# A change to a kernel

A Trainium2 kernel in raw Bass. Each change is traced through the code before it is run; then its result is given, and at the end why.

## The inputs

From the reference program:

~~~python
kernel_name = 'mk_decoder_preln_d1_seqx_r2_3ebc81'
~~~

The reference program's inputs, by name, type and shape:

~~~text
x: float32 [4, 2048, 512]
ctx_1024: float32 [4, 77, 512]
L0_attn_log_dt: float32 [64]
L0_attn_log_Lambda_real: float32 [64]
L0_attn_Lambda_imag: float32 [64]
L0_attn_V: complex64 [64, 64]
L0_attn_Vinv: complex64 [64, 64]
L0_xattn_Wq: float32 [512, 512]
L0_xattn_Wk: float32 [512, 512]
L0_xattn_Wv: float32 [512, 512]
L0_xattn_Wo: float32 [512, 512]
L0_ffn_W_exp: float32 [512, 2048]
L0_ffn_b_exp: float32 [2048]
L0_ffn_up_weights: float32 [11, 1024, 2, 2]
L0_ffn_up_bias: float32 [2048]
L0_ffn_down_weights: float32 [11, 1024, 2, 2]
L0_ffn_W_con: float32 [2048, 512]
L0_ffn_b_con: float32 [512]
L0_ffn_down_bias: float32 [512]
~~~

## The kernel

This version passes the check below. Parts that the changes do not touch are left out, as marked.

~~~python
import concourse.bass as bass
from concourse import mybir
from contextlib import ExitStack
import math
def decoder_layer(nc, x, ctxT, log_dt, log_re, lam_im, vt, vinv, wqT, wkT, wvT, woT, wexpT, bexp, upbias,
                  lo_up, lo_dn, hi_up, hi_dn, wcon, bcon, dbias, ident_in, out):
    F32, F32R, I32 = mybir.dt.float32, mybir.dt.float32r, mybir.dt.int32
    ALU = mybir.AluOpType
    ACT = mybir.ActivationFunctionType
    AX = mybir.AxisListType
    P = 128
    NB, S, D = x.shape
    HS = vt.shape[0]
    L = ctxT.shape[2] // x.shape[0]
# ... lines 15 to 17 left out
    KC = D // P
    HPC = P // HD
    CK = HPC * L
    LP = L + L % 2
# ... lines 22 to 24 left out
    CKP = 2 * P + KU
    VW = [2 * HD, HPC * HD, HPC * HD]
    V_AT = [0, VW[0], VW[0] + VW[1], sum(VW)]
    assert 2 * L <= P + L and 2 * P < CK <= 2 * P + KB
    MC = HID // P
    LOS = 7
    HIS = 4
    LOW = lo_up.shape[1]
    GT = 512
    LG = P // MC
    XS = 5
    STAGES = 8
    T = GT // P
    NG = NB * S // GT
# ... lines 39 to 48 left out
    x_g = x.rearrange("t (g p) d -> g p t d", p=P)
    x1_d = nc.dram_tensor("x1_scratch", [NB * S, D], F32).ap()
    x2_d = nc.dram_tensor("x2_scratch", [NB * S, D], F32).ap()
    x1_st = x1_d.rearrange("(t g p) d -> g p t d", t=NB, p=P)
# ... lines 53 to 55 left out
    kt_d = nc.dram_tensor("kt_scratch", [2, P, KC, NB * L], F32).ap()
    VT = -(-NB * L // P)
    v_rows = [min(P, NB * L - P * i) for i in range(VT)]
    v_d = nc.dram_tensor("v_scratch", [2, NB * L, D], F32).ap()
# ... lines 60 to 67 left out
    WB, RING, GR = 2, 7, 4
    wup_d = nc.dram_tensor("wup_scratch", [P, UNITS, 2, HW], F32).ap()
    wdn_d = nc.dram_tensor("wdn_scratch", [P, UNITS, 2, HW], F32).ap()
    raw = lambda a: a.bitcast(F32)
    rows = lambda w: w.rearrange("(k p) n -> p k n", p=P)
    base = -(-nc.sbuf_base // 64) * 64
    class Region:
        def __init__(self, at):
            self.at = at
        def put(self, name, shape, dt):
            size = 4 * math.prod(shape[1:])
            t = nc.alloc_sbuf_tensor_at(name, shape, dt, offset=self.at)
            self.at += -(-size // 32) * 32
            return t
# ... lines 82 to 99 left out
    xa = r1.put("xa", [P, XS, T, D], F32)
    wa_at = r1.at
    xu = r1.put("xu", [P, MC, D], F32)
    yg = nc.alloc_sbuf_tensor_at("yg", [P, MC, D], F32, offset=wa_at)
    mq_up_at = r1.at
# ... lines 105 to 111 left out
    rh = r1.put("rh", [P, NB * HS], F32R)
    rl = r1.put("rl", [P, NB * HS], F32R)
    wb_at = r1.at
    xg = r1.put("xg", [P, MC, D], F32)
    yd = nc.alloc_sbuf_tensor_at("yd", [P, MC, D], F32, offset=wb_at)
    wgd_at = r1.at
    wgd = r1.put("wgd", [P, LOW], F32)
    wgu_at = r1.at
    wgu = r1.put("wgu", [P, LOW], F32)
# ... lines 121 to 124 left out
    stage = [nc.alloc_sbuf_tensor_at(f"stage{i}", [P, D], F32, offset=at) for i, at in enumerate(stage_at)]
    paths = [r1.put(n, [P, MC, MC], F32) for n in ("path_up", "path_dn")]
    be = r1.put("be", [P, MC], F32)
    ubs = r1.put("ubs", [P, MC], F32)
    bg = r1.put("bg", [P, MC], F32)
    ubg = r1.put("ubg", [P, MC], F32)
    bits = r1.put("bits", [P, HIS, 2], F32)
    same = r1.put("same", [P, LG], F32)
    sel, tree = [], []
    for m, n in enumerate(("up", "dn")):
# ... lines 135 to 142 stand in the diff
    rs = Region(wb_at)
    wk = rs.put("wk", [P, KC, D], F32)
    wv = rs.put("wv", [P, KC, D], F32)
    vsh = rs.put("vsh", [P, VT, D], F32R)
    vsl = rs.put("vsl", [P, VT, D], F32R)
    assert rs.at <= wgd_at
    half_at = lambda t, i: xt1_at + 4 * KC * GT * (2 * t + i)
    hw = [nc.alloc_sbuf_tensor_at(n, [P, MC, HIS, MC // 2, 2, 2], F32, offset=at) for n, at in (("hw_up", mq_up_at), ("hw_dn", mq_dn_at))]
    rt = Region(half_at(1, 1))
    sm = rt.put("sm", [HS, 32], F32)
    vt_s = rt.put("vt_s", [HS, HS, 2], F32)
    vi_s = rt.put("vi_s", [HS, HS, 2], F32)
    vr, vi, avr, avi, avn, t0, t1 = (rt.put(n, [HS, HS], F32) for n in ("vr", "vi", "avr", "avi", "avn", "t0", "t1"))
    ur2, ui2, un2 = (rt.put(n, [HS, 2, HS], F32) for n in ("ur2", "ui2", "un2"))
    wr2 = [rt.put(f"wr2_{k}", [HS, 2 * HS], F32) for k in range(NB - 1)]
    wi2 = [rt.put(f"wi2_{k}", [HS, 2 * HS], F32) for k in range(NB - 1)]
    assert rt.at <= half_at(1, 1) + 4 * KC * GT
# ... lines 160 to 163 left out
    wq_raw = nc.alloc_sbuf_tensor_at("wq_raw", [P, KC, D], F32, offset=r2.at)
# ... lines 165 to 172 left out
    assert r2.at <= xt1_at
# ... lines 174 to 182 left out
    wo_raw = nc.alloc_sbuf_tensor_at("wo_raw", [P, KC, D], F32, offset=r2.at)
# ... lines 184 to 192 left out
    assert r2.at <= nc.sbuf_usable_end
# ... lines 194 to 196 left out
    assert prep.at <= gap_end
    r3 = Region(free_first)
    X = r3.put("X", [P, 2 * T, D], F32)
# ... lines 200 to 205 left out
    assert len(spots) >= 2 * PROD
    xth, xtl = [], []
    for i, o in enumerate((0, 3, 1, 2, 6, 5, 4)):
        xth.append((o, nc.alloc_sbuf_tensor_at(f"xth{o}", [P, 2, GT], F32R, offset=spots[2 * i])))
        xtl.append((o, nc.alloc_sbuf_tensor_at(f"xtl{o}", [P, 2, GT], F32R, offset=spots[2 * i + 1])))
    xth, xtl = [t for _, t in sorted(xth, key=lambda v: v[0])], [t for _, t in sorted(xtl, key=lambda v: v[0])]
    U = nc.alloc_sbuf_tensor_at("U", [P, 4, GT], F32, offset=after_keep + 4 * T * D)
    before = spots[-1] + 8 * GT
    r3 = Region(before + -(-(free_values - before) // (4 * GT)) * 4 * GT)
    assert r3.at - free_values <= 4 * GT
# ... lines 216 to 225 left out
    ob = nc.alloc_sbuf_tensor_at("ob", [P, D], F32, offset=places.pop(0))
    for at in spots[2 * PROD:]:
        places += [at, at + 4 * GT]
    assert len(places) >= 4 * HC
    G = [[nc.alloc_sbuf_tensor_at(f"G{q}_{c}", [P, GT], F32, offset=places[4 * c + q]) for c in range(HC)] for q in range(4)]
    ob2 = nc.alloc_sbuf_tensor_at("ob2", [P, D], F32, offset=places[4 * HC - 1])
    lo_at = [MC * (2 ** (s + 1) - 2) for s in range(LOS + 1)]
    tup = wgu[:, lo_at[LOS - 1]:lo_at[LOS]]
    tdn = wgd[:, lo_at[LOS - 1]:lo_at[LOS]]
    with ExitStack() as ctx:
        def sem(name):
            return ctx.enter_context(nc.semaphore(name))
        ps = ctx.enter_context(nc.psum_tensor("ps", [P, 8, 512], F32))
        s5_loaded, ident_loaded, kctx_loaded, wv_loaded = (
            sem(n) for n in ("s5_loaded", "ident_loaded", "kctx_loaded", "wv_loaded"))
        lo_loaded = [sem("lo_up_loaded"), sem("lo_dn_loaded")]
        xu_loaded = [sem(f"xu_loaded{q}") for q in range(4)]
        bias_loaded = sem("bias_loaded")
        yg_loaded = [sem(f"yg_loaded{q}") for q in range(4)]
        hw_loaded = [sem("hw_up_loaded"), sem("hw_dn_loaded")]
# ... lines 246 to 248 left out
        s5_act, s5_dve, s5_pe = sem("s5_act"), sem("s5_dve"), sem("s5_pe")
        r_zero, r_hi, r_lo = sem("r_zero"), sem("r_hi"), sem("r_lo")
        kv_pe, kv_hi, kv_lo = sem("kv_pe"), sem("kv_hi"), sem("kv_lo")
        kt_stored, v_stored = sem("kt_stored"), sem("v_stored")
        lo_step, tup_ready, tdn_ready = sem("lo_step"), sem("tup_ready"), sem("tdn_ready")
# ... lines 254 to 256 left out
        x_loaded, x1_stored = [sem(f"x_loaded{i}") for i in range(XS)], sem("x1_stored")
        ln_step, ln_var, ln_pow, ln_ready = sem("ln_step"), sem("ln_var"), sem("ln_pow"), sem("ln_ready")
        half_ready, xn1_ready = sem("half_ready"), sem("xn1_ready")
# ... lines 260 to 351 left out
        for h in range(HPC):
            r = 0
            while r < L:
                c, at = divmod(h * L + r, P)
                n = min(L - r, P - at)
                pieces += [(h, r, n, c, at)] + [(h, r, n, c, at + KB)] * (c == 2)
                r += n
        assert [(h, c) for h, _, _, c, _ in pieces] == [(0, 0), (1, 0), (1, 1), (2, 1), (3, 1), (3, 2), (3, 2)]
        def split3(pe, bank, parts, first=True, last=True, go_on=False):
            n = 3 * len(parts)
            i = 0
            for ah, al, bh, bl in parts:
                for a, b in ((ah, bh), (ah, bl), (al, bh)):
                    mm = pe.matmul(bank, a, b, start=first and i == 0, stop=last and i == n - 1, skip_group_check=go_on)
# ... lines 366 to 374 stand in the diff
        x_turns = lambda g: 16 * (g // XS + 1)
        group_end = lambda g: sum(PER_GROUP[:g + 1])
        def pieces_at(g, c):
            first, m = group_end(g) - PER_GROUP[g], PER_GROUP[g]
# ... lines 379 to 382 left out
        @block.sync
        def _(sp):
            for k, v in enumerate((log_dt, log_re, lam_im)):
# ... lines 386 to 424 stand in the diff
            def load_v(b):
                for hl, t in ((0, vh), (1, vl)):
                    for h, r, n, c, at in pieces:
                        to = V_AT[c] + h * HD
                        src = v_d[hl, b * L + r:b * L + r + n, :].rearrange("k (f n) -> k f n", f=KC)
                        sp.dma_start(raw(t[at:at + n, :, to:to + HD]),
# ... lines 431 to 452 left out
            def bias_rows(n):
# ... lines 454 to 456 left out
                elif n == DL + 3:
                    staged(DL)
                    sp.dma_start(ubs[:, :], b_d[1].rearrange("a (q p) -> p (a q)", p=P), allow_slow_non_contiguous=True).then_inc(ubs_loaded, 16)
            def quarter(g):
                if YG_AT <= g < YG_AT + 4:
                    q = g - YG_AT
                    sp.wait_ge(piece_pe, LU + 4 * q + 4)
                    w = wcon.rearrange("(p j) n -> p j n", j=MC)
                    sp.dma_start(yg[:, 4 * q:4 * q + 4, :], w[:, 4 * q:4 * q + 4, :]).then_inc(yg_loaded[q], 16)
# ... lines 466 to 471 stand in the diff
                    q = g - YD_AT
                    staged(BL)
                    sp.wait_ge(piece_pe, UH + 4 * q + 4)
                    by_chunk = wh_d.rearrange("(c p) n -> p c n", p=P)
                    sp.dma_start(yd[:, 4 * q:4 * q + 4, :], by_chunk[:, 4 * q:4 * q + 4, :]).then_inc(yd_loaded[q], 16)
            for g in range(NG):
                for c in range(KC):
# ... lines 479 to 484 stand in the diff
                        if g and g + 4 < NG:
                            load_x(g + 4)
                        quarter(g)
# ... lines 488 to 492 left out
                sp.dma_start(x1_st[g], xa[:, xslot(g), :, :]).then_inc(x1_stored, 16)
# ... lines 494 to 523 left out
            def store_wc(n):
# ... lines 525 to 529 left out
                sp.dma_start(to[:, :, 0], raw(wc_h[:, :, :])).then_inc(wc_stored, 16)
# ... lines 531 to 536 left out
            for g in range(2, NG - 2):
# ... lines 538 to 541 left out
                if b and g % GB == 0:
                    if b < NB - 1:
# ... lines 544 to 549 left out
            def load_ring(n):
                p, b = divmod(n, UNITS)
# ... lines 552 to 554 left out
                sp.dma_start(raw(ring[:, n % RING]), d[:, WB * b:WB * (b + 1)]).then_inc(w_loaded[n % RING], 16)
# ... lines 556 to 605 left out
        def _(pool):
# ... lines 607 to 609 left out
            def low_paths(w, up, loaded, ready, stages=range(1, LOS)):
                pool.wait_ge(loaded, 16)
                for s in stages:
                    n = 2 ** s
                    old, new = w[:, lo_at[s - 1]:lo_at[s]], w[:, lo_at[s]:lo_at[s + 1]]
                    if up:
                        new = new.rearrange("p (c o l) -> p c o l", o=2, l=n)
                        old = old.rearrange("p (c l) -> p c l", l=n).unsqueeze(2).broadcast_to([P, MC, 2, n])
                    else:
                        new = new.rearrange("p (h o) -> p h o", o=2)
                        old = old.unsqueeze(2).broadcast_to([P, MC * n, 2])
                    ins = nc.gpsimd.tensor_tensor(new, new, old, ALU.mult)
                    if s < LOS - 1:
# ... lines 623 to 629 stand in the diff
                pool.wait_ge(half_ready, 1)
                pool.wait_ge(ln_var, n + 1)
                nc.gpsimd.tensor_tensor(rstd[:, :], var_e[:, :], mhalf[:, :], ALU.pow).then_inc(ln_pow, 1)
# ... lines 633 to 640 stand in the diff
                eye = same[:, :].unsqueeze(1).broadcast_to([P, MC * MC, LG])
                nc.gpsimd.tensor_tensor(out, path, eye, ALU.mult).then_inc(mq_ready, 1)
            picks = Link(pool, pool_sel)
# ... lines 644 to 650 left out
            def pick_bit(m, n):
                b = n if m else HIS - 1 - n
                pool.wait_ge(bits_step, 1)
                pool.wait_ge(hw_loaded[m], 16)
                q = MC // 2 >> n
                if m == 0:
                    own = hw[0][:, :, b].rearrange("p j q o i -> p j (q o) i")
                    pick(sel[0][b][:, :, :, :].rearrange("p j q o -> p j (q o)"), own[:, :, 0:2 * q, 0], own[:, :, 0:2 * q, 1], b, [P, MC, 2 * q])
                else:
                    own = hw[1][:, :, b, 0:MC // 2:1 << n]
                    pick(sel[1][b][:, :, :, :], own[:, :, :, 0, :], own[:, :, :, 1, :], b, [P, MC, q, 2])
                for s in range(b) if m == 0 else range(b + 1, HIS):
                    w = hw[m][:, :, s].rearrange("p j q o i -> p j q (o i)")
# ... lines 664 to 669 left out
            def join(m):
# ... lines 671 to 673 left out
                for s, out in zip(at[1:], (tree[m][0][:, :, :], tree[m][1][:, :, :], paths[m][:, :, :])):
# ... lines 675 to 678 left out
                        w = w.rearrange("p j l o -> p j o l")
                    else:
                        new = out.rearrange("p j (h i) -> p j h i", i=2)
# ... lines 682 to 697 stand in the diff
                if g == 5:
                    for n in range(1, HIS):
                        pick_bit(0, n)
# ... lines 701 to 716 left out
            pool.wait_ge(bias_loaded, 32)
            nc.gpsimd.tensor_tensor(up_b[:, :], ubs[:, :], ubg[:, :], ALU.add).then_inc(upb_ready, 1)
            def norm(g, has):
                if not has(0):
                    return
                if has(1):
                    rsqrt(NG + 1 + g, xn2_ready, g + 1)
# ... lines 724 to 727 left out
                for t in range(T):
                    pool.wait_ge(rinv_ready, T * g + t + 1)
                    e = es[t % 2][:, :, 0:CK].rearrange("p f (h k) -> p f h k", k=L)
                    r = rinv[:, t % 2, :].rearrange("p (f h) -> p f h", f=KC)
                    for f in range(KC):
                        mul = nc.gpsimd.tensor_tensor(e[:, f], e[:, f], r[:, f].unsqueeze(2).broadcast_to([P, HPC, L]), ALU.mult)
                    mul.then_inc(p_ready, 1)
                    if g == NG - 1 and t == 1:
                        rsqrt(2 * NG, xn2_ready, NG)
                    if g == NG - 1 and t == T - 1:
                        rsqrt(2 * NG + 1, xn3_ready, 1)
# ... lines 739 to 758 left out
            for p in range(NP):
                if p < NP - 1:
                    for i in range(2):
                        rsqrt(2 * NG + 2 * p + 2 + i, xn3_ready, 2 * p + 2 + i)
# ... lines 763 to 773 left out
        def _(act):
            A = nc.scalar.activation
            col = lambda k: sm[:, k:k + 1]
            act.wait_ge(s5_dve, 1)
            A(col(13), col(12), ACT.Sin)
            A(col(14), col(12), ACT.Sin, scale=0.5).then_inc(s5_act, 1)
            def apply_tile(xs, xn, t):
                return A(xn[:, t, :], xs[:, t, :], ACT.Identity, bias=nmr[:, t:t + 1], scale=rstd[:, t:t + 1])
# ... lines 782 to 785 left out
            def apply1(g, tiles=range(T)):
                act.wait_ge(ln_ready, g + 1)
                after(act, t1_done, KC * g)
                for t in tiles:
                    pairs = xn1[:, t // 2 * 2 * D:(t // 2 + 1) * 2 * D].rearrange("p (b t n) -> p t b n", t=2, n=HS)
                    A(pairs[:, t % 2], xa[:, xslot(g), t, :].rearrange("p (b n) -> p b n", n=HS), ACT.Identity,
                      bias=nmr[:, t:t + 1], scale=rstd[:, t:t + 1]).then_inc(xn1_ready, 1)
            def hi1_piece(g, c):
                act.wait_ge(t1_done, KC * g + c + 1)
                A(xt1h[:, g % 2, c, :], ps[:, c, :], ACT.Copy).then_inc(hi1_done, 1)
# ... lines 796 to 806 stand in the diff
                for h in range(min(2, NB - k)):
# ... lines 808 to 821 stand in the diff
                after(act, stage_out[n % STAGES], 16 * (n // STAGES))
                rows = 1 if BL <= n < UH or BH <= n < DL else P
                ins = A(stage[n % STAGES][0:rows, :], bank[0:rows], ACT.Copy)
                ins.then_inc(piece_act, 1)
            def apply2(g):
                act.wait_ge(ln_ready, NG + g + 1)
                apply(x1[:, g % 4], xn2, xn2_ready)
# ... lines 829 to 836 stand in the diff
                        if g + 1 < NG:
# ... lines 838 to 843 stand in the diff
                        A(wqh[:, :, :], wq_raw[:, :, :], ACT.Copy, scale=SCALE).then_inc(wq_hi, 1)
                    if g == NG - 1 and c == 2:
                        apply2(0)
# ... lines 847 to 862 left out
            def raw_x(p, i, bank, to=None):
# ... lines 864 to 867 left out
                A(rawx[:, to // 2, to % 2, :], ps[:, bank, :], ACT.Copy).then_inc(x3_raw, 1)
            def hi_x3(p, o):
                act.wait_ge(x3_raw, 8 * p + (8 if p or o not in (B11, B21) else 4))
                after(act, x3_mix, 4 * p + MIX_BEFORE[o])
                A(xth[o][:, :, :], rawx[:, X_SOURCE[o]], ACT.Copy).then_inc(x3_hi, 1)
            def high_weights(n):
                act.wait_ge(wc_ready, n + 1)
                A(wc_h[:, :, :], wc_s[:, :, :], ACT.Copy).then_inc(wc_hi, 1)
            def load_table(func):
                act.wait_ge(half_ready, 1)
                A(unused[:, :], mhalf[:, 0:1], func)
            load_table(ACT.Exp)
            his = Slots(act_hi, HI_SLOTS)
            def attn_act(g, has):
                his.start()
                def hi(out, n):
# ... lines 884 to 887 left out
                    his.done(A(out, bank, ACT.Copy), hi_slot(g, n))
# ... lines 889 to 902 left out
                def exp(t):
                    if has(0):
                        act.wait_ge(top_ready, T * g + t + 1)
                        for h in range(HB, HPC):
                            for f in range(KC):
                                at, j = h * KC + f, f * HPC + h
                                e = A(es[t % 2][:, f, h * L:(h + 1) * L], ps[:, h, f * LP:f * LP + L], ACT.Exp,
# ... lines 910 to 914 left out
                        e = es[t % 2][:, :, 0:HB * L]
                        A(e, e, ACT.Exp).then_inc(exp_done, 1)
# ... lines 917 to 935 left out
                if g == 1:
                    act.wait_ge(wo_loaded, 16)
                    A(woh[:, :, :], wo_raw[:, :, :], ACT.Copy).then_inc(wo_hi, 1)
# ... lines 939 to 985 left out
            def gelu(p, c, q, i, chunk, src=None):
# ... lines 987 to 989 left out
                A(dst, dst if src is None else src, ACT.Gelu, bias=up_b[:, chunk:chunk + 1]).then_inc(gelu_done, 1)
            def hi_g(p, e):
                o, c = divmod(e, HC)
# ... lines 993 to 1005 left out
                A(gh[e % GR][:, :], src, ACT.Copy).then_inc(g_hi, 1)
            for p in range(NP):
                more = p < NP - 1
                for c in range(HC):
# ... lines 1010 to 1016 left out
                    A(U[:, 2 - 2 * (c % 2)], ps[:, 4 * (c % 2) + UP_BANK[A11], :], ACT.Copy).then_inc(first_copied, 1)
# ... lines 1018 to 1030 left out
                for e in range(GR, UNITS):
# ... lines 1032 to 1034 left out
                    if e == HC - 1 + GR:
                        act.wait_ge(unit_done, dn_unit(p, HC - 1))
                        act.wait_ge(up_sum, summed(p, HC - 1, SUM_12))
                        A(U[:, 0:2], ps[:, DN_BANK[A11]:DN_BANK[A11] + 2, :], ACT.Copy).then_inc(first_copied, 1)
# ... lines 1039 to 1044 left out
        def _(dve):
            V = nc.vector
            col = lambda k: sm[:, k:k + 1]
            link = Link(dve, ln_step)
# ... lines 1049 to 1068 left out
            V.tensor_scalar(col(12), col(11), PI_CLAMP, -PI_CLAMP, ALU.min, ALU.max).then_inc(s5_dve, 1)
# ... lines 1070 to 1076 left out
            V.tensor_copy(vi[:, :], vt_s[:, :, 1]).then_inc(s5_dve, 1)
# ... lines 1078 to 1084 left out
            link(V.tensor_scalar(t1[:, :], vr[:, :], col(17), None, ALU.mult))
            V.scalar_tensor_tensor(avr[:, :], vr[:, :], col(16), t0[:, :], ALU.mult, ALU.add)
            link(V.scalar_tensor_tensor(avi[:, :], vi[:, :], col(16), t1[:, :], ALU.mult, ALU.add))
            V.tensor_scalar(avn[:, :], avi[:, :], -1.0, None, ALU.mult).then_inc(s5_dve, 1)
            setup_steps = link.n
            def spread(xs, tiles):
                for t in tiles:
                    ins = V.bn_stats(st[:, t, :], xs[:, t, :])
                return ins
            def moments(n, others=(None,) * 4):
                link = Link(dve, ln_step, setup_steps + LN_STEPS * n + 1)
                if others[0]:
                    others[0]()
                dve.wait_ge(ln_step, setup_steps + LN_STEPS * n + 1)
                after(dve, ln_ready, n)
                V.tensor_tensor(msum[:, :], st[:, :, 1], st[:, :, 4], ALU.add)
                V.tensor_tensor(nsq[:, :], st[:, :, 1], st[:, :, 4], ALU.subtract)
                link(V.tensor_tensor(sq[:, :], st[:, :, 2], st[:, :, 5], ALU.add), others[1])
                V.tensor_scalar(nmean[:, :], msum[:, :], -0.5, None, ALU.mult)
                link(V.tensor_tensor(nsq[:, :], nsq[:, :], nsq[:, :], ALU.mult), others[2])
                link(V.scalar_tensor_tensor(sq[:, :], nsq[:, :], D / 4, sq[:, :], ALU.mult, ALU.add), others[3])
                V.tensor_scalar(var_e[:, :], sq[:, :], 1.0 / D, EPS, ALU.mult, ALU.add).then_inc(ln_var, 1)
            def stats(n, xs, *others):
                spread(xs, range(T)).then_inc(ln_step, 1)
                moments(n, *others)
            def stats1(g, *others):
                dve.wait_ge(x_loaded[xslot(g)], x_turns(g) if xslot(g) in [xslot(o) for o in range(g)] else 16)
                stats(g, xa[:, xslot(g)], *others)
            def bit_masks():
                dve.wait_ge(ident_loaded, 16)
                V.tensor_reduce(same[:, :], ident[:, :].rearrange("p (c l) -> p l c", l=LG), AX.X, ALU.add)
                for b in range(HIS):
                    cols = ident[:, :].rearrange("p (a v r) -> p v a r", v=2, r=LG << b)
                    for v in range(2):
# ... lines 1119 to 1139 stand in the diff
                    half = slice(h * HS, (h + 1) * HS)
                    cols = slice((k + h) * HS, (k + h + 1) * HS)
# ... lines 1142 to 1154 stand in the diff
                ins = spread(x1[:, g % 4], tiles)
                if tiles[-1] == T - 1:
                    ins.then_inc(ln_step, 1)
            def moments2(g):
                moments(NG + g)
            def lo_pre(out, hi, n):
                dve.wait_ge(pre_hi, n + 1)
# ... lines 1162 to 1169 stand in the diff
                    lows[1]()
                    lows = lows[2:]
                for c in range(KC):
                    n = KC * g + c
                    if g == NG - 1 and c == KC - 1:
                        for o in range(KC):
                            lo_pre(xt2l[:, o, :], xt2h[:, o, :], o)
# ... lines 1177 to 1185 stand in the diff
                    spread2(0, range(T))
                    moments2(0)
            spread2(1, range(T))
# ... lines 1189 to 1191 left out
            def spread3(g):
                dve.wait_ge(x2_loaded[g % 2], 16 * (g // 2) + 16)
                spread(X[:, g % 2 * T:(g % 2 + 1) * T], range(T)).then_inc(ln_step, 1)
            def mix_weights(n):
                link = Link(dve, wc_step, 2 * n)
                two = lambda o, a, b, op: V.tensor_tensor(wc_s[:, o], wc_s[:, a], wc_s[:, b], op)
# ... lines 1198 to 1203 left out
            def low_weights(n, part):
                dve.wait_ge(wc_hi, n + 1)
                ops = slice(0, 4) if part == 0 else slice(4, PROD)
                sub(wc_s[:, ops], wc_s[:, ops], wc_h[:, ops]).then_inc(wc_lo, 1)
# ... lines 1208 to 1221 left out
            def lo_x3(p, o):
                dve.wait_ge(x3_hi, x_split(p, o))
                sub(xtl[o][:, :, :], rawx[:, X_SOURCE[o]], xth[o][:, :, :]).then_inc(x3_lo, 1)
            los = Slots(dve_slot, SLOTS)
            def attn_dve(g, has):
                los.start()
                def lo(out, hi, n):
# ... lines 1229 to 1232 left out
                    los.done(sub(out, bank, hi), n)
# ... lines 1234 to 1253 left out
                def shift(t):
# ... lines 1255 to 1257 left out
                    sc = ps[:, 0:HPC, 0:KC * LP].rearrange("p h (f k) -> p h f k", k=LP)[:, :, :, 0:L]
# ... lines 1259 to 1263 left out
                    V.tensor_tensor(es[t % 2][:, :, 0:HB * L].rearrange("p f (h k) -> p h f k", k=L), sc[:, 0:HB],
                                    mx[:, 0:HB].unsqueeze(3).broadcast_to([P, HB, KC, L]), ALU.subtract).then_inc(e_ready, 1)
                def sums(t):
# ... lines 1267 to 1270 left out
                    V.tensor_reduce(rsum[:, t % 2, :].rearrange("p (f h) -> p f h", f=KC)[:, :, 0:HB],
                                    es[t % 2][:, :, 0:HB * L].rearrange("p f (h k) -> p f h k", k=L), AX.X, ALU.add).then_inc(sum_step, 1)
# ... lines 1273 to 1316 left out
                if g == NG:
                    moments(2 * NG + 1)
# ... lines 1319 to 1327 left out
                if g == 1:
                    dve.wait_ge(wo_hi, 1)
                    sub(wol[:, :, :], wo_raw[:, :, :], woh[:, :, :]).then_inc(wo_lo, 1)
# ... lines 1331 to 1345 left out
                if g == NG - 1:
                    moments(2 * NG)
# ... lines 1348 to 1384 left out
            def lo_g(p, e):
                o, c = divmod(e, HC)
# ... lines 1387 to 1389 left out
                sub(gl[e % GR][:, :], src, gh[e % GR][:, :]).then_inc(g_lo, 1)
# ... lines 1391 to 1453 left out
            for p in range(NP):
                more = p < NP - 1
                for c in range(HC):
# ... lines 1457 to 1465 left out
                    def look(ts):
                        for t in ts:
# ... lines 1468 to 1471 left out
                            if t == T - 1:
                                ins.then_inc(ln_step, 1)
                                moments(2 * NG + n)
# ... lines 1475 to 1515 left out
                        dn_add(p, DN_AT.index(e))
        @block.tensor
        def _(pe):
# ... lines 1519 to 1533 stand in the diff
                    two(ps[0:HS, 0, 128:256], vr[:, :], U[0], vi[:, :], U[2])
                    mm = two(ps[0:HS, 0, 256:384], vr[:, :], U[1], vi[:, :], U[0])
                else:
                    pe.wait_ge(s5_dve, 3 + k)
                    wr, wi = wr2[k - 1][:, :], wi2[k - 1][:, :]
                    mm = two(ps[:, k, 0:HS], wr, avr[:, :], wi, avn[:, :])
                    if k < NB - 1:
# ... lines 1541 to 1552 stand in the diff
                    for b in range(2 * KC):
                        c, at = b // 2, (2 * (b % 2) + h) * P
                        if h == 0 and b % 2 == 0 and (not isinstance(g, int) or g):
                            pe.wait_ge(lo1_done, KC * g + c - 3)
                        mm = pe.transpose(ps[:, c, at:at + P], xn1[:, (h * 2 * KC + b) * P:(h * 2 * KC + b + 1) * P], ident[:, :])
                        if h == 1 and b % 2 == 1:
                            mm.then_inc(t1_done, 1)
            def out1(g, c):
# ... lines 1561 to 1563 left out
                for b in range(2):
                    for h in range(2):
                        at = (2 * b + h) * P
                        sl, w = slice(at, at + P), (NB - 2 * h) * HS
                        out_at = (b + 1) * NB * HS
                        mm = split3(pe, ps[:, 4 + n % 2, out_at - w:out_at],
                                    [(xt1h[:, g % 2, c, sl], xt1l[:, g % 2, c, sl], rh[:, 0:w], rl[:, 0:w])],
                                    first=(h == 0), last=(h == 1))
                mm.then_inc(s5_done, 1)
            def piece(n):
                after(pe, piece_act, max(n - 1, 0))
                bank = ps[:, 6 + n % 2, :]
# ... lines 1576 to 1581 stand in the diff
                    mm = pe.matmul(bank, tup[:, c * P:(c + 1) * P], xu[:, c, :], start=True, stop=True)
                elif n < BL:
                    j = n - DH
# ... lines 1585 to 1588 left out
                    mm = pe.matmul(bank, mq[1][:, j, :], yg[:, j, :], start=True, stop=True)
                elif n < UH:
                    if n == BL:
                        pe.wait_ge(bias_loaded, 32)
                    for i in range(4):
                        c = 4 * (n - BL) + i
                        mm = pe.matmul(bank[0:1, i * P:(i + 1) * P], be[:, c:c + 1], tup[:, c * P:(c + 1) * P], start=True, stop=True)
                elif n < BH:
# ... lines 1597 to 1601 left out
                    for i in range(KC):
                        cols = slice(i * P, (i + 1) * P)
                        mm = pe.matmul(bank[:, cols], xg[:, j, cols], mq[0][:, j, :], start=True, stop=True)
                elif n < DL:
                    if n == BH:
                        pe.wait_ge(bg_loaded, 16)
                    for i in range(4):
                        j = 4 * (n - BH) + i
                        mm = pe.matmul(bank[0:1, i * P:(i + 1) * P], bg[:, j:j + 1], mq[0][:, j, :], start=True, stop=True)
                else:
                    c = n - DL
                    if c == 0:
                        pe.wait_ge(tdn_ready, 1)
                    if c % 4 == 0:
                        pe.wait_ge(yd_loaded[c // 4], 16)
                    mm = pe.matmul(bank, tdn[:, c * P:(c + 1) * P], yd[:, c, :], start=True, stop=True)
                mm.then_inc(piece_pe, 1)
            def turn2(bank, c):
                for t in range(T):
                    mm = pe.transpose(bank[:, t * P:(t + 1) * P], xn2[:, t, c * P:(c + 1) * P], ident[:, :])
                return mm
            def query(bank, o):
                cols = slice(o * P, (o + 1) * P)
                return split3(pe, bank, [(wqh[:, k, cols], wql[:, k, cols], xt2h[:, k, :], xt2l[:, k, :]) for k in range(KC)])
# ... lines 1626 to 1636 stand in the diff
                        for k in range(KC):
                            turn2(ps[:, k, :], k).then_inc(pre_pe, 1)
                    for n in pieces_at(g, c):
                        piece(n)
# ... lines 1641 to 1647 left out
            def turn3(p, i, bank):
                pe.wait_ge(xn3_ready, 2 * p + (2 if p else 1 + i // 2 % 2))
                grp, f = i // 2 % 2, i // 4 * 2 + i % 2
                for t in range(T):
                    mm = pe.transpose(ps[:, bank, t * P:(t + 1) * P], X[:, grp * T + t, f * P:(f + 1) * P], ident[:, :])
                mm.then_inc(x3_pe, 1)
            slots = Slots(pe_slot, SLOTS)
            def attn_pe(g, has):
# ... lines 1656 to 1664 left out
                def scores(t):
# ... lines 1666 to 1678 left out
                    for f in range(KC):
                        cols = slice(f * LP, (f + 1) * LP)
                        for i, (q, k) in enumerate(((q_hi, kh), (q_hi, kl), (q_lo, kh))):
                            for h in range(HPC):
                                at = slice(h * HD, (h + 1) * HD)
                                mm = pe.matmul(ps[:, h, cols], q[at, f, tok], k[at, b, f, :], start=(i == 0), stop=(i == 2))
                    mm.then_inc(s_done, 1)
                def turn_p(t, d):
# ... lines 1687 to 1689 left out
                    for q in range(3):
                        b = bank(P_SLOT[t] + q)
                        for j in range(4):
                            keys = es[t % 2][:, j, q * P:min(q * P + P, CKP)]
                            mm = pe.transpose(b[0:keys.shape[1], j * P:(j + 1) * P], keys, ident[:, :])
                        slots.done(mm, P_SLOT[t] + q)
# ... lines 1696 to 1701 left out
                def values(f):
# ... lines 1703 to 1711 left out
                    for i, (c, v, pt) in enumerate(passes):
                        mm = pe.matmul(b[0:VW[c]], v[:, f, V_AT[c]:V_AT[c + 1]], pt,
                                       start=(i == 0), stop=(i == len(passes) - 1))
                    slots.done(mm, V_SLOT[f])
# ... lines 1716 to 1815 left out
            def down(p, e):
                j, c = divmod(e, HC)
# ... lines 1818 to 1835 left out
                for t in range(T):
                    tok = slice(t * P, (t + 1) * P)
                    out = ps[:, DN_BANK[j] + t // 2, t % 2 * HW:(t % 2 + 1) * HW]
                    mm = split3(pe, out, [(gh[e % GR][:, tok], gl[e % GR][:, tok], wh, wl)],
                                first=c == 0 and t % 2 == 0 and j in (A11, S2, S3, S1), last=c == HC - 1, go_on=True)
                    if p == NP - 1 and e == UNITS - 1 and t == T // 2 - 1:
                        mm.then_inc(last_half, 1)
                mm.then_inc(unit_done, 1)
# ... lines 1844 to 1873 left out
def kernel(**inputs):
# ... lines 1875 to 1885 left out
    arrays = {
# ... lines 1887 to 1898 left out
        "bexp": by_chunk(get("L0_ffn_b_exp")),
        "upbias": by_chunk(get("L0_ffn_up_bias")),
        "lo_up": f(_inner_paths(up_w, 7, True)),
        "lo_dn": f(_inner_paths(dn_w, 7, False)),
        "hi_up": wide(up_w),
        "hi_dn": wide(dn_w),
# ... lines 1905 to 1918 left out
~~~

## The check

Each version is built for the chip and then run in the instruction-level simulator with its race detector on. The run must end, and the outputs must be finite and agree with the reference within bounds. A version can fail by a data race, a semaphore race, a deadlock, NaN or inf, wrong values, a read of memory that it has not written, or a refusal by the build. The simulator fills memory that was never written with NaN and refuses most reads of bytes that still belong to an earlier tile.

## Change 1, to the kernel above

~~~diff
--- before.py
+++ after.py
@@ -135,8 +135,9 @@
         sel.append([r1.put(f"sel_{n}{b}", [P, MC, 1 << (b if m == 0 else HIS - 1 - b), 2], F32) for b in range(HIS)])
         tree.append([r1.put(f"tree_{n}{i}", [P, MC, 4 << i], F32) for i in range(2)])
     assert r1.at <= nc.sbuf_usable_end, (r1.at, nc.sbuf_usable_end)
+    cT = nc.alloc_sbuf_tensor_at("cT", [P, KC, NB * L], F32, offset=mq_up_at)
+    assert KC * NB * L <= MC * P
     rs = Region(after_keep + 4 * T * D)
-    cT = rs.put("cT", [P, KC, NB * L], F32)
     kth = rs.put("kth", [P, KC, NB * L], F32R)
     ktl = rs.put("ktl", [P, KC, NB * L], F32R)
     assert rs.at <= after_keep + 4 * 3 * T * D
@@ -366,9 +367,9 @@
                     i += 1
             return mm
         LU, DH, BL, UH, BH, DL = 0, MC, 2 * MC, 2 * MC + 4, 3 * MC + 4, 3 * MC + 8
-        YG_AT, XG_AT, YD_AT = 1, 4, 9
+        YG_AT, XG_AT, YD_AT = 3, 6, 10
         PIECES = 4 * MC + 8
-        PER_GROUP = [6, 6, 4, 4, 4, 4, 4, 4, 4, 4, 4, 4, 4, 5, 5, 6]
+        PER_GROUP = [0, 3, 5, 5, 5, 5, 5, 5, 5, 5, 5, 5, 5, 5, 5, 4]
         assert sum(PER_GROUP) == PIECES and len(PER_GROUP) == NG
         stage_turns = lambda n, i: 16 * ((n - i + STAGES - 1) // STAGES)
         xslot = lambda g: (g + 3) % XS
@@ -386,39 +387,41 @@
                 sp.dma_start(sm[:, k:k + 1], v).then_inc(s5_loaded, 16)
             sp.dma_start(vt_s[:, :, :], vt).then_inc(s5_loaded, 16)
             sp.dma_start(vi_s[:, :, :], vinv).then_inc(s5_loaded, 16)
+            def load_x(g):
+                sp.dma_start(xa[:, xslot(g), :, :], x_g[g]).then_inc(x_loaded[xslot(g)], 16)
+            load_x(0)
             sp.dma_start(ident[:, :], ident_in).then_inc(ident_loaded, 16)
             sp.dma_start(cT[:, :, :], ctxT).then_inc(kctx_loaded, 16)
             sp.dma_start(wk[:, :, :], rows(wkT)).then_inc(kctx_loaded, 16)
+            sp.dma_start(wgu[:, :], lo_up).then_inc(lo_loaded[0], 16)
+            load_x(1)
             sp.dma_start(wv[:, :, :], rows(wvT)).then_inc(wv_loaded, 16)
-            sp.dma_start(wgu[:, :], lo_up).then_inc(lo_loaded[0], 16)
-            def load_x(g):
-                sp.dma_start(xa[:, xslot(g), :, :], x_g[g]).then_inc(x_loaded[xslot(g)], 16)
-            load_x(0)
+            load_x(2)
             sp.dma_start(wgd[:, :], lo_dn).then_inc(lo_loaded[1], 16)
-            load_x(1)
             by_row = lambda w: w.rearrange("q s k e -> q (s k e)").unsqueeze(0).broadcast_to([MC, P, HIS * (MC // 2) * 4])
             wexp_v = wexpT.rearrange("(c p) n -> p c n", p=P)
-            for q in range(4):
+            def load_xu(q):
                 sp.dma_start(xu[:, 4 * q:4 * q + 4, :], wexp_v[:, 4 * q:4 * q + 4, :]).then_inc(xu_loaded[q], 16)
-                if q == 0:
-                    load_x(2)
-                if q == 1:
-                    sp.dma_start(hw[1][:, :, :, :, :, :], by_row(hi_dn)).then_inc(hw_loaded[1], 16)
-            sp.dma_start(be[:, :], bexp).then_inc(bias_loaded, 16)
-            sp.dma_start(ubg[:, :], upbias.rearrange("(l j) c -> c l j", j=MC), allow_slow_non_contiguous=True).then_inc(bias_loaded, 16)
+            load_xu(0)
+            load_xu(1)
             sp.wait_ge(kv_lo, KC)
             sp.dma_start(kt_d[0], raw(kth[:, :, :])).then_inc(kt_stored, 16)
             sp.dma_start(kt_d[1], raw(ktl[:, :, :])).then_inc(kt_stored, 16)
-            sp.wait_ge(kv_lo, KC + VT)
-            for hl, t in ((0, vsh), (1, vsl)):
-                full = NB * L // P
-                sp.dma_start(v_d[hl, 0:full * P].rearrange("(i p) n -> p i n", p=P), raw(t[:, 0:full, :])).then_inc(v_stored, 16)
-                sp.dma_start(v_d[hl, full * P:], raw(t[0:v_rows[full], full, :])).then_inc(v_stored, 16)
+            load_xu(2)
             sp.wait_ge(kt_stored, 32)
             load_x(3)
+            sp.dma_start(hw[1][:, :, :, :, :, :], by_row(hi_dn)).then_inc(hw_loaded[1], 16)
+            load_xu(3)
             load_x(4)
-            sp.dma_start(hw[0][:, :, :, :, :, :], by_row(hi_up)).then_inc(hw_loaded[0], 16)
-            sp.wait_ge(v_stored, 64)
+            sp.dma_start(be[:, :], bexp).then_inc(bias_loaded, 16)
+            sp.dma_start(ubg[:, :], upbias.rearrange("(l j) c -> c l j", j=MC), allow_slow_non_contiguous=True).then_inc(bias_loaded, 16)
+            def store_v():
+                sp.wait_ge(kv_lo, KC + VT)
+                for hl, t in ((0, vsh), (1, vsl)):
+                    full = NB * L // P
+                    sp.dma_start(v_d[hl, 0:full * P].rearrange("(i p) n -> p i n", p=P), raw(t[:, 0:full, :])).then_inc(v_stored, 16)
+                    sp.dma_start(v_d[hl, full * P:], raw(t[0:v_rows[full], full, :])).then_inc(v_stored, 16)
+                sp.dma_start(hw[0][:, :, :, :, :, :], by_row(hi_up)).then_inc(hw_loaded[0], 16)
             def load_k(b):
                 for hl, t in ((0, kh), (1, kl)):
                     sp.dma_start(raw(t[:, b % 2, :, 0:L]), kt_d[hl, :, :, b * L:(b + 1) * L]).then_inc(k_loaded, 16)
@@ -466,6 +469,7 @@
                 if XG_AT <= g < XG_AT + 4:
                     q = g - XG_AT
                     staged(DH)
+                    sp.wait_ge(v_stored, 64)
                     by_group = wl_d.rearrange("(p j) n -> p j n", j=MC)
                     sp.dma_start(xg[:, 4 * q:4 * q + 4, :], by_group[:, 4 * q:4 * q + 4, :]).then_inc(xg_loaded[q], 16)
                 if YD_AT <= g < YD_AT + 4:
@@ -479,6 +483,8 @@
                     for n in pieces_at(g, c):
                         piece_out(n)
                         bias_rows(n)
+                    if g == 2 and c == 0:
+                        store_v()
                     if c == 1:
                         if g:
                             stored(sp, x1_stored, g - 1)
@@ -623,7 +629,6 @@
                         link(ins)
                     else:
                         ins.then_inc(ready, 1)
-            low_paths(wgu, True, lo_loaded[0], tup_ready, range(1, LOS - 1))
             nc.gpsimd.memset(mhalf[:, :], -0.5).then_inc(half_ready, 1)
             def rsqrt(n, read, count):
                 after(pool, read, count)
@@ -633,8 +638,9 @@
                 pool.wait_ge(ln_pow, n + 1)
                 nc.gpsimd.tensor_tensor(nmr[:, :], nmean[:, :], rstd[:, :], ALU.mult).then_inc(ln_ready, 1)
             rsqrt(0, xn1_ready, 0)
+            low_paths(wgu, True, lo_loaded[0], tup_ready, range(1, LOS - 1))
+            rsqrt(1, xn1_ready, T)
             low_paths(wgu, True, lo_loaded[0], tup_ready, range(LOS - 1, LOS))
-            rsqrt(1, xn1_ready, T)
             def high_matrix(m):
                 out = mq[m][:, :, :].rearrange("p j (c l) -> p (j c) l", l=LG)
                 path = paths[m][:, :, :].rearrange("p j c -> p (j c)").unsqueeze(2).broadcast_to([P, MC * MC, LG])
@@ -682,16 +688,16 @@
                         old = first.unsqueeze(3).broadcast_to([P, MC, n, 2])
                     picks(nc.gpsimd.tensor_tensor(new, old, w, ALU.mult))
                     first, n = out, 2 * n
-            low_paths(wgd, False, lo_loaded[1], tdn_ready)
             for g in range(NG - 1):
                 rsqrt(g + 2, xn1_ready, T * (g + 2))
                 if g == 0:
+                    low_paths(wgd, False, lo_loaded[1], tdn_ready)
+                if g == 1:
                     pick_bit(1, 0)
-                if g == 1:
+                if g == 2:
                     for n in range(1, HIS):
                         pick_bit(1, n)
                     join(1)
-                if g == 2:
                     high_matrix(1)
                 if g == 4:
                     pick_bit(0, 0)
@@ -796,11 +802,17 @@
             def hi1(g):
                 for c in range(KC):
                     hi1_piece(g, c)
-            for f in range(KC):
+            def key_hi(f):
                 act.wait_ge(kv_pe, f + 1)
                 A(kth[:, f, :], ps[:, 4 + f, 0:NB * L], ACT.Copy).then_inc(kv_hi, 1)
+            def value_hi(k):
+                act.wait_ge(kv_pe, KC + k + 1)
+                A(vsh[0:v_rows[k], k, :], ps[0:v_rows[k], 6 + k % 2, :], ACT.Copy).then_inc(kv_hi, 1)
             act.wait_ge(r_zero, 1)
             for k in range(NB):
+                if k == NB - 1:
+                    key_hi(0)
+                    apply1(0, range(2))
                 act.wait_ge(s5_pe, k + 1)
                 if k < NB - 1:
                     act.wait_ge(s5_dve, 4 + k)
@@ -808,14 +820,13 @@
                     half = slice(h * HS, (h + 1) * HS)
                     hi = A(rh[half, (k + h) * HS:(k + h + 1) * HS], ps[half, k, 0:HS], ACT.Copy, scale=2.0)
                 hi.then_inc(r_hi, 1)
-                if k == VT - 1:
-                    apply1(0)
-                if k < VT:
-                    act.wait_ge(kv_pe, KC + k + 1)
-                    A(vsh[0:v_rows[k], k, :], ps[0:v_rows[k], 4 + k, :], ACT.Copy).then_inc(kv_hi, 1)
+            apply1(0, range(2, T))
+            key_hi(1)
             for c in range(KC):
                 hi1_piece(0, c)
+            key_hi(2)
             apply1(1)
+            key_hi(3)
             def piece_back(n):
                 act.wait_ge(piece_pe, n + 1)
                 bank = ps[:, 6 + n % 2, :]
@@ -829,8 +840,6 @@
             def hi_pre(out, n):
                 act.wait_ge(pre_pe, n + 1)
                 A(out, ps[:, n % KC, :], ACT.Copy).then_inc(pre_hi, 1)
-            act.wait_ge(tup_ready, 1)
-            act.wait_ge(tdn_ready, 1)
             for g in range(NG):
                 for c in range(KC):
                     for d in {0: (0, 1), 1: (2, 3)}.get(c, ()):
@@ -838,6 +847,12 @@
                             hi1_piece(g + 1, d)
                     if c > 1 and g + 2 < NG:
                         apply1(g + 2, range(2 * c - 4, 2 * c - 2))
+                    if g == 0 and c > 1:
+                        value_hi(c - 2)
+                    if g == 1 and c == 0:
+                        value_hi(2)
+                        act.wait_ge(tup_ready, 1)
+                        act.wait_ge(tdn_ready, 1)
                     if g == NG - 2 and c == 1:
                         act.wait_ge(wq_loaded, 16)
                         act.wait_ge(x1_stored, 16 * (NG - 4))
@@ -1119,21 +1134,24 @@
                         ins = V.tensor_reduce(bits[:, b, v:v + 1], cols[:, v], AX.XY, ALU.add)
                 ins.then_inc(bits_step, 1)
             sub = lambda o, a, b: V.tensor_tensor(o, a, b.bitcast(F32), ALU.subtract)
-            bit_masks()
-            for f in range(KC):
+            def key_lo(f):
                 dve.wait_ge(kv_hi, f + 1)
                 sub(ktl[:, f, :], ps[:, 4 + f, 0:NB * L], kth[:, f, :]).then_inc(kv_lo, 1)
-            for k in range(NB):
+            def value_lo(k):
+                dve.wait_ge(kv_hi, KC + k + 1)
+                n = v_rows[k]
+                sub(vsl[0:n, k, :], ps[0:n, 6 + k % 2, :], vsh[0:n, k, :]).then_inc(kv_lo, 1)
+            for k in range(NB - 1):
                 dve.wait_ge(s5_pe, k + 1)
-                if k < NB - 1:
-                    V.tensor_copy(wr2[k][:, :], ps[0:HS, k, 128:128 + 2 * HS])
-                    V.tensor_copy(wi2[k][:, :], ps[0:HS, k, 256:256 + 2 * HS]).then_inc(s5_dve, 1)
-                if k < VT:
-                    dve.wait_ge(kv_hi, KC + k + 1)
-                    n = v_rows[k]
-                    sub(vsl[0:n, k, :], ps[0:n, 4 + k, :], vsh[0:n, k, :]).then_inc(kv_lo, 1)
-                if k < 2:
-                    stats1(k)
+                V.tensor_copy(wr2[k][:, :], ps[0:HS, k, 128:128 + 2 * HS])
+                V.tensor_copy(wi2[k][:, :], ps[0:HS, k, 256:256 + 2 * HS]).then_inc(s5_dve, 1)
+                if k == 0:
+                    dve.wait_ge(x_loaded[xslot(0)], 16)
+                    spread(xa[:, xslot(0)], range(0, 2))
+                if k == 1:
+                    spread(xa[:, xslot(0)], range(2, T)).then_inc(ln_step, 1)
+                    moments(0)
+            key_lo(0)
             for k in range(NB):
                 dve.wait_ge(r_hi, k + 1)
                 for h in range(min(2, NB - k)):
@@ -1142,13 +1160,13 @@
                     lo = V.scalar_tensor_tensor(rl[half, cols], ps[half, k, 0:HS], 2.0,
                                                 rh[half, cols].bitcast(F32), ALU.mult, ALU.subtract)
                 lo.then_inc(r_lo, 1)
+            key_lo(1)
             def lo1_piece(g, c):
                 dve.wait_ge(hi1_done, KC * g + c + 1)
                 sub(xt1l[:, g % 2, c, :], ps[:, c, :], xt1h[:, g % 2, c, :]).then_inc(lo1_done, 1)
-            def lo1(g):
-                for c in range(KC):
-                    lo1_piece(g, c)
-            lo1(0)
+            stats1(1, [lambda c=c: lo1_piece(0, c) for c in range(KC)])
+            key_lo(2)
+            key_lo(3)
             def spread2(g, tiles):
                 if tiles[0] == 0:
                     dve.wait_ge(x1_loaded, 16 * g + 16)
@@ -1162,8 +1180,8 @@
                 sub(out, ps[:, n % KC, :], hi).then_inc(pre_lo, 1)
             for g in range(NG):
                 lows = [lambda c=c: lo1_piece(g + 1, c) for c in range(KC)] if g + 1 < NG else []
-                if g + 2 < NG:
-                    stats1(g + 2, [lows[0], lows[1], None, None])
+                if g + 2 < NG and g:
+                    stats1(g + 2, [lows[0], lows[1], None, (lambda: value_lo(2)) if g == 1 else None])
                     lows = lows[2:]
                 elif g == NG - 2:
                     lows[0]()
@@ -1177,9 +1195,15 @@
                     dve.wait_ge(s5_done, n + 1)
                     xs = xa[:, xslot(g), :, c * P:(c + 1) * P].rearrange("p t (b n) -> p b t n", b=2)
                     V.tensor_tensor(xs, xs, ps[:, 4 + n % 2, :].rearrange("p (b t n) -> p b t n", b=2, t=T), ALU.add).then_inc(x1_ready, 1)
-                    if c == 0:
+                    if c == 0 and g:
                         for low in lows:
                             low()
+                    if g == 0 and c == 1:
+                        stats1(2, lows)
+                    if g == 0 and c in (1, 2):
+                        value_lo(c - 1)
+                    if g == 1 and c == 0:
+                        bit_masks()
                 if g == NG - 2:
                     dve.wait_ge(wq_hi, 1)
                     V.scalar_tensor_tensor(wql[:, :, :], wq_raw[:, :, :], SCALE, raw(wqh[:, :, :]), ALU.mult, ALU.subtract).then_inc(wq_lo, 1)
@@ -1519,15 +1543,21 @@
             def two(bank, a, b, c, d):
                 pe.matmul(bank, a, b, start=True, stop=False)
                 return pe.matmul(bank, c, d, start=False, stop=True)
-            pe.wait_ge(kctx_loaded, 32)
-            for f in range(KC):
-                for k in range(KC):
+            def keys(n, m):
+                for i in range(n, m):
+                    f, k = divmod(i, KC)
                     mm = pe.matmul(ps[:, 4 + f, 0:NB * L], wk[:, k, f * P:(f + 1) * P], cT[:, k, :], start=(k == 0), stop=(k == KC - 1))
+                    if k == KC - 1:
+                        mm.then_inc(kv_pe, 1)
+            def values_in(k):
+                pe.wait_ge(wv_loaded, 16)
+                pe.wait_ge(kv_lo, k + 3)
+                for c in range(KC):
+                    mm = pe.matmul(ps[0:v_rows[k], 6 + k % 2, :], cT[:, c, k * P:k * P + v_rows[k]], wv[:, c, :], start=(c == 0), stop=(c == KC - 1))
                 mm.then_inc(kv_pe, 1)
             flat = lambda w: w[:, :, :].rearrange("q a p -> q (a p)")
             pe.wait_ge(s5_dve, 2)
             U = (flat(ur2), flat(ui2), flat(un2))
-            pe.wait_ge(wv_loaded, 16)
             for k in range(NB):
                 if k == 0:
                     two(ps[:, 0, 0:HS], U[0], vr[:, :], U[2], vi[:, :])
@@ -1541,12 +1571,9 @@
                         two(ps[0:HS, k, 128:256], avr[:, :], wr, avn[:, :], wi)
                         mm = two(ps[0:HS, k, 256:384], avr[:, :], wi, avi[:, :], wr)
                 mm.then_inc(s5_pe, 1)
-                if k == VT:
-                    break
-                pe.wait_ge(kv_lo, k + 1)
-                for c in range(KC):
-                    mm = pe.matmul(ps[0:v_rows[k], 4 + k, :], cT[:, c, k * P:k * P + v_rows[k]], wv[:, c, :], start=(c == 0), stop=(c == KC - 1))
-                mm.then_inc(kv_pe, 1)
+                if k == 0:
+                    pe.wait_ge(kctx_loaded, 32)
+                keys(2 * k, 2 * k + 2)
             def t1(g):
                 for h in range(2):
                     pe.wait_ge(xn1_ready, T * g + 2 * h + 2)
@@ -1576,6 +1603,7 @@
                 if n < DH:
                     c = n - LU
                     if c == 0:
+                        pe.wait_ge(kv_lo, KC + VT)
                         pe.wait_ge(tup_ready, 1)
                     if c % 4 == 0:
                         pe.wait_ge(xu_loaded[c // 4], 16)
@@ -1626,11 +1654,22 @@
             pe.wait_ge(ident_loaded, 16)
             pe.wait_ge(r_lo, NB)
             t1(0)
-            pe.wait_ge(kv_lo, KC + VT)
+            keys(2 * KC, 3 * KC)
             for g in range(NG):
-                if g + 1 < NG:
+                if g and g + 1 < NG:
                     t1(g + 1)
                 for c in range(KC):
+                    if g == 0:
+                        if c == 1:
+                            keys(3 * KC, 4 * KC)
+                        if c == 2:
+                            t1(1)
+                        if c < 2:
+                            pe.wait_ge(kv_lo, c + 1)
+                        else:
+                            values_in(c - 2)
+                    if g == 1 and c == 0:
+                        values_in(2)
                     if g == NG - 1 and c == KC - 1:
                         pe.wait_ge(xn2_ready, 1)
                         pe.wait_ge(lo1_done, KC * NG)
~~~

### Trace

1. Hunks in diff order.
 - `cT` moves to `mq_up_at`; `kth`, `ktl` now start region `rs`.
 - `YG_AT, XG_AT, YD_AT` and `PER_GROUP` change.
 - The sync prologue is reordered; the `v_d` stores and the `hw[0]` load move into `store_v()`.
 - `quarter` gains a `v_stored` wait; `store_v()` runs at g=2, c=0.
 - Pool: `rsqrt(0)` comes before the up paths, `rsqrt(1)` before their last stage; dn paths move into the loop, and the `pick_bit(1, ...)` picks, already in it, move one group later.
 - ACT: `key_hi`, `value_hi` are spread out; `tup_ready`/`tdn_ready` waits move to g=1, c=0.
 - DVE: `key_lo`, `value_lo`, split `spread`, moved `stats1` and `bit_masks`.
 - PE: `keys` in slices, `values_in` in banks 6/7, `t1(1)` moved, `piece(0)` waits on `kv_lo`.

2. Sizes. `keys(2 * k, 2 * k + 2)` over k and then `keys(2 * KC, ...)` fit NB=4, KC=4. The literal calls `value_hi(0..2)` fit VT=3, so NB*L lies in 257 to 384. With MC=16 the piece bounds are DH=16, BL=32, UH=36, BH=52, DL=56, PIECES=72. The new `PER_GROUP` sums to 0+3+13*5+4=72 over 16 entries, so its assert holds.

3. Does `cT` clash at `mq_up_at`? At most 4*384=1536 words, under 2048. The other printed tenant is `hw_up`, loaded in `store_v` after `sp.wait_ge(kv_lo, KC + VT)`. kv_lo=7 is raised by `value_lo(2)`, which waited kv_hi 7, which waited kv_pe 7, raised by the last matmul that reads `cT`. `high_matrix(0)` comes later still, behind `hw_loaded[0]`. Closed. `kth`, `ktl` keep their bound of `after_keep + 4 * 3 * T * D`. x3 and x4 go to slots 1 and 2 and are loaded after `sp.wait_ge(kt_stored, 32)`; x0, x1, x2 use slots 3, 4, 0. If `xa` starts at `after_keep` (that line is left out), all of this is disjoint.

4. `wk`, `wv`, `vsh`, `vsl` share `wb_at` with `xg`. The former wait on v_stored before the group loop is gone. The first `xg` load is at g=6 behind `sp.wait_ge(v_stored, 64)`, and v_stored 64 follows kv_lo 7, so the PE reads of `wk`, `wv` are over too. The stores run at g=2 on the same queue, so that wait can be met. Later reads of `v_d` are issued by the same queue; the call sites of `load_v` are left out.

5. PE startup. After s5 k=0 comes `pe.wait_ge(kctx_loaded, 32)`. Slices: k=0 and 1 finish key 0 (kv_pe 1), k=2 and 3 finish key 1 (kv_pe 2). Keys use banks 4 and 5 while s5 uses banks 0 to 3. An open group in bank 4 survives, since by the Trainium skill's PSUM page a first matmul clears only its own bank's bits.
 DVE copies bank k for k=0..2, raising s5_dve to 4, 5, 6; PE k=1..3 waits 4, 5, 6. ACT waits `s5_dve, 4 + k` before reading the same bank, and DVE returns to it after r_hi. No two engines meet in one of these banks.

6. Can ACT at k=3 stall everything? `key_hi(0)` needs kv_pe 1, issued at PE k=1. `apply1(0, range(2))` needs ln_ready 1: DVE `moments(0)` at k=1, then Pool `rsqrt(0)`, now ahead of the low paths and preceded by the `mhalf` memset. x0 is loaded early on sync. DVE's `key_lo(0)` needs kv_hi 1, issued before ACT waits s5_pe 4. DVE then reaches r_lo 4. No cycle.
 The split `spread` covers tiles 0,1 at k=0 and 2,3 at k=1; only the latter increments ln_step, the one step per group that `moments` expects. VectorE is a strict FIFO, so the later bn_stats increment covers the earlier ones.

7. Next stretch. PE `t1(0)` waits r_lo 4 and xn1_ready 2 then 4; `apply1(0, range(2, T))` supplies the latter. Then key 2 goes to bank 6, kv_pe 3. ACT runs `key_hi(1)`, four `hi1_piece`, `key_hi(2)`, `apply1(1)`, `key_hi(3)`. `apply1(1)` needs ln_ready 2: DVE `stats1(1, ...)` after `key_lo(1)`, with its four `lo1_piece(0, c)` fed by hi1_done 1 to 4, then `rsqrt(1)` after xn1_ready 4. DVE then wants kv_hi 4, hence kv_pe 4, which is `keys(3 * KC, 4 * KC)` at PE g=0, c=1. PE gets there past c=0, which waits kv_lo 1, already met. `out1(0, 0)` has left-out waits; its printed inputs (xt1h, xt1l, rh, rl) are ready.

8. Group 0. At PE c=1, kv_lo 2 frees bank 5. At c=2, `t1(1)` waits lo1_done 1 to 4 and xn1_ready 6, 8: both met. DVE c=1 runs `stats1(2, lows)`, needing hi1_done 5 to 8, which ACT gives at c=0,1 after `t1(1)`. PE reaches `t1(1)` without needing DVE's later work.
 `values_in(0)` waits kv_lo 3 (key 2 out of bank 6); `values_in(1)` waits kv_lo 4 (key 3 out of bank 7); `values_in(2)` at g=1 waits kv_lo 5 (value 0 out of bank 6). ACT `value_hi(0)` at c=2 follows `apply1(2, 0..1)`, which needs ln_ready 3, from `moments(2)` and `rsqrt(2)` after xn1_ready 8. DVE calls `value_lo(0)` after stats and `value_lo(1)` at c=2. Counts kv_pe 5, 6, kv_hi 5, 6, kv_lo 5, 6 line up.

9. Group 1. PE `t1(2)` needs lo1_done 5 to 8, done in `stats1(2, lows)`. `values_in(2)` raises kv_pe 7; ACT c=0 does hi1 pieces, then `value_hi(2)`; DVE's `stats1(3, ...)` calls `value_lo(2)` as its fourth callback before any s5_done wait of g=1. `piece(0)` waits kv_lo 7, which has no dependence on later PE work. x3 arrives after kt_stored, which needed only kv_lo 4. Pieces 0 and 1 start in banks 6 and 7 after all value reads. Closed.

10. Staging. ACT's wait on tup/tdn moved to g=1, c=0. Group 0 has zero pieces, so no staging should precede it; the rule inside `pieces_at` is left out, and whether it handles m=0 and m=3 cannot be read. Pool reaches tdn in g=0 after `rsqrt(2)`, independent of this wait. Stages 1..5 of the up paths are all linked (`s < LOS - 1`), so the later stage 6 reads finished data.

11. Piece schedule. Ends per group: 3, 8, 13, 18, 23, 28, 33, 38, 43, 48, 53, 58, 63, 68, 72 for g=1..15. `yg` q=0..3 at g=3..6 needs piece_pe 4, 8, 12, 16: met by earlier groups, since g=5 has reached 23. Uses: pieces 16 (g4), 20 (g5), 24 (g6), 28 (g7), each one group after its load. `xg` at g=6..9 serves pieces 36, 40, 44, 48 in g=8..11. `yd` at g=10..13 needs 40, 44, 48, 52 against 43, 48, 53, 58 by the ends of g=9..12, and serves 56, 60, 64, 68 in g=12..15. No load is issued behind a piece that needs it.

12. Masks and picks. `bit_masks()` runs at DVE g=1, c=0; Pool's `pick_bit(1, 0)` waits bits_step 1 after `rsqrt(3)`, and `high_matrix(1)` follows `rsqrt(4)`, before piece 16 at g=4. `hw[1]` is loaded in the prologue; `hw[0]` at sync g=2 precedes `pick_bit(0, 0)` at Pool g=4. These close on the printed waits.

13. Weighing. The riskiest new access is the `hw[0]` DMA over `cT`, closed by `sp.wait_ge(kv_lo, KC + VT)`; next is the reuse of banks 6/7, closed by `pe.wait_ge(kv_lo, k + 3)` and the wait in `piece(0)`. No cycle was found across the four engines. The residue is left-out lines, chiefly `pieces_at`. The forecast is a pass.

Verdict before the run: it passes the check (chance of passing: 87 in 100).

### Result

The version passed the check. It also gave the right result on a Trainium2 chip.

## Why change 1 passed

A near version deadlocked:

~~~text
DeadlockException: Deadlock detected!
simulate(): machine quiescent with 21 timeline(s) still parked — deadlock:
  core 0 I-13607: parked on SemWait { wait: SyncWait { sync_type: semaphore, id: 137, ant_name: Some("kv_lo"), wait_mode: sem_ge_imm, wait_value: Some(7), wait_reg: None }, receive_overhead_ns: 12 }
  core 0 I-2013: parked on SemWait { wait: SyncWait { sync_type: semaphore, id: 143, ant_name: Some("bits_step"), wait_mode: sem_ge_imm, wait_value: Some(1), wait_reg: None }, receive_overhead_ns: 8 }
[cut]
~~~

From that version to this one:

~~~diff
--- before.py
+++ after.py
@@ -1182,5 +1182,5 @@
                 lows = [lambda c=c: lo1_piece(g + 1, c) for c in range(KC)] if g + 1 < NG else []
                 if g + 2 < NG and g:
-                    stats1(g + 2, [lows[0], lows[1], None, None])
+                    stats1(g + 2, [lows[0], lows[1], None, (lambda: value_lo(2)) if g == 1 else None])
                     lows = lows[2:]
                 elif g == NG - 2:
@@ -1204,5 +1204,4 @@
                         value_lo(c - 1)
                     if g == 1 and c == 0:
-                        value_lo(2)
                         bit_masks()
                 if g == NG - 2:
@@ -1605,4 +1604,5 @@
                     c = n - LU
                     if c == 0:
+                        pe.wait_ge(kv_lo, KC + VT)
                         pe.wait_ge(tup_ready, 1)
                     if c % 4 == 0:
@@ -1671,5 +1671,4 @@
                     if g == 1 and c == 0:
                         values_in(2)
-                        pe.wait_ge(kv_lo, KC + VT)
                     if g == NG - 1 and c == KC - 1:
                         pe.wait_ge(xn2_ready, 1)
~~~

The riskiest place is the third value tile at g=1. PE runs `values_in(2)`, and `value_lo(2)` on DVE must raise `kv_lo` to KC + VT = 7 before `piece(0)` reuses bank 6.

The near version put `pe.wait_ge(kv_lo, KC + VT)` straight after `values_in(2)`, ahead of that group's products. DVE called `value_lo(2)` only after its g=1, c=0 add, behind `dve.wait_ge(s5_done, n + 1)`, which is 5 there. PE could not supply that fifth product while it waited for `kv_lo`, so the two engines waited on each other. The message shows `kv_lo` parked at 7 (likely PE, since the message names no engine) and `bits_step` parked at 1 (likely Pool's `pick_bit`, because `bit_masks()` stood behind the same DVE wait).

In this version `value_lo(2)` is the fourth callback of `stats1(3, ...)`, before any `s5_done` wait of g=1. Its inputs come from `values_in(2)` and ACT's `value_hi(2)`, with `t1(2)` ahead of them in PE's stream; none of the three needs that DVE add. The PE wait now stands in `piece(0)`, where it still guards the bank. The rule comes from the code: each engine takes its stream in order, so a wait must not precede what its own producer needs. Each of the two moves alone: not run.

The trace in hindsight. The forecast was right. Step 9 decided it: it placed `value_lo(2)` "before any s5_done wait of g=1" and found that the `piece(0)` wait needs no later PE work. That rules out the cycle the near version had. 

Steps 7 and 10 rested partly on left-out lines: the waits in `out1` and the rule of `pieces_at` for groups with 0 or 3 pieces. Step 3 assumed where `xa` starts, and step 4 left the calls of `load_v` open. The simulator pass settles these doubts for the simulated run, and the correct chip result is one run beside it.

To carry over. When work is spread into a pipelined loop, check for each moved wait that its producer's engine does not first wait on something the waiting engine issues only after that wait.
